# A change to a kernel

A Trainium2 kernel in raw Bass. Each change is traced through the code before it is run; then its result is given, and at the end why.

## The inputs

From the reference program:

~~~python
kernel_name = 'mk_seq_postln_d2_jaxref_r8_a6da7d'
~~~

The reference program's inputs, by name, type and shape:

~~~text
L0_attn_x: float32 [8, 512, 128]
L0_attn_w_qkv: float32 [384, 128]
L0_attn_w_fc: float32 [128, 128]
L0_attn_b_fc: float32 [128]
L0_attn_gamma: float32 [128]
L0_attn_beta: float32 [128]
L0_ffn_ln1_scale: float32 [128]
L0_ffn_ln1_shift: float32 [128]
L0_ffn_wq: float32 [128, 128]
L0_ffn_wk: float32 [128, 128]
L0_ffn_wv: float32 [128, 128]
L0_ffn_wo: float32 [128, 128]
L0_ffn_bo: float32 [128]
L0_ffn_ln2_scale: float32 [128]
L0_ffn_ln2_shift: float32 [128]
L0_ffn_gate_w: float32 [128, 8]
L0_ffn_w1: float32 [8, 128, 256]
L0_ffn_w2: float32 [8, 128, 256]
L0_ffn_w3: float32 [8, 256, 128]
L1_attn_Wq: float32 [128, 128]
L1_attn_Wk: float32 [128, 128]
L1_attn_Wv: float32 [128, 128]
L1_attn_Wr: float32 [128, 128]
L1_attn_u_bias: float32 [16, 8]
L1_attn_v_bias: float32 [16, 8]
L1_ffn_U1: float32 [128, 32]
L1_ffn_V1: float32 [32, 512]
L1_ffn_b1: float32 [512]
L1_ffn_U2: float32 [512, 32]
L1_ffn_V2: float32 [32, 128]
L1_ffn_b2: float32 [128]
~~~

## The kernel

This version passes the check below. Parts that the changes do not touch are left out, as marked.

~~~python
from contextlib import ExitStack
import concourse.bass as bass
from concourse import mybir
F32 = mybir.dt.float32
BF16 = mybir.dt.bfloat16
U32 = mybir.dt.uint32
F32R = mybir.dt.float32r
ACT = mybir.ActivationFunctionType
ALU = mybir.AluOpType
AX_X = mybir.AxisListType.X
P = 128
NB = 8
L = 512
NT = L // P
H = 16
DH = 8
G = 4
NG = H // G
NI = NB * NG
VW = DH + 1
TERMS_Q = (0, 0, 0, 1, 1, 2)
TERMS_K = (0, 1, 2, 0, 1, 0)
SK = DH * len(TERMS_Q)
NE = 8
HID = 256
FF = 512
RANK = 32
EPS = 1e-5
HW = 16
BIG = -1e30
Q = 32
TG = G * NT
W = L + Q
HT = TG // 2
CW = HT * W + P - Q
class Chain:
    def __init__(self, eng, sem, n, per):
        self.eng, self.sem, self.n, self.per, self.k = eng, sem, n, per, 0
    def step(self, ins):
        self.k += 1
        ins.then_inc(self.sem, 1)
        self.eng.wait_ge(self.sem, self.n * self.per + self.k)
    def done(self):
        assert self.k == self.per, (self.k, self.per)
class Semaphores:
    def __init__(self, nc, earlier=None):
        self.nc, self.all = nc, []
        self.earlier = earlier
    def new(self, name):
        self.all.append(self.nc.alloc_semaphore(name))
        return self.all[-1]
    def block(self, ctx):
        if self.earlier is not None:
            self.nc.clear_and_free_semaphores(self.earlier.all)
        return ctx.enter_context(self.nc.Block())
    def finish(self):
        self.nc.clear_and_free_semaphores(self.all)
        self.nc.all_engine_barrier()
def row_on_all(v, width=P):
    return bass.AP(tensor=v.tensor, offset=v.offset, ap=[[0, P], [1, width]])
class Norm:
    def __init__(self, ctx, nc, sems, name):
        self.stats = ctx.enter_context(nc.sbuf_tensor(name + "_stats", [P, NT, 6], F32))
        self.mv = ctx.enter_context(nc.sbuf_tensor(name + "_mv", [P, NT, 2], F32))
        self.rstd = ctx.enter_context(nc.sbuf_tensor(name + "_rstd", [P, NT], F32))
        self.var_eps = ctx.enter_context(nc.sbuf_tensor(name + "_var_eps", [P, NT], F32))
        self.consts = ctx.enter_context(nc.sbuf_tensor(name + "_consts", [P, 2, NT], F32))
        self.consts_set = sems.new(name + "_consts_set")
        self.eps_added = sems.new(name + "_eps_added")
        self.passes = sems.new(name + "_passes")
        self.stats_ready = sems.new(name + "_stats_ready")
        self.var_ready = sems.new(name + "_var_ready")
        self.rstd_ready = sems.new(name + "_rstd_ready")
    def moments(self, dve, x, count):
        for t in range(NT):
            last = dve.bn_stats(self.stats[:, t, :], x[:, t, :])
        last.then_inc(self.stats_ready, 1)
        dve.wait_ge(self.stats_ready, count)
        dve.sem_inc(self.passes, 1)
        for t in range(NT):
            last = dve.bn_aggr(self.mv[:, t, :], self.stats[:, t, :])
        last.then_inc(self.var_ready, 1)
    def root(self, pool, count):
        pool.wait_ge(self.var_ready, count)
        pool.tensor_tensor(self.var_eps[:, :], self.mv[:, :, 1], self.consts[:, 0, :], ALU.add)\
            .then_inc(self.eps_added, 1)
        pool.wait_ge(self.eps_added, count)
        pool.tensor_tensor(self.rstd[:, :], self.var_eps[:, :], self.consts[:, 1, :], ALU.pow)\
            .then_inc(self.rstd_ready, 1)
    def constants(self, pool):
        pool.memset(self.consts[:, 0, :], EPS).then_inc(self.consts_set, 1)
        pool.memset(self.consts[:, 1, :], -0.5).then_inc(self.consts_set, 1)
        pool.wait_ge(self.consts_set, 2)
    def apply(self, dve, out, x, count):
        dve.wait_ge(self.rstd_ready, count)
        for t in range(NT):
            last = dve.tensor_scalar(out[:, t, :], x[:, t, :], self.mv[:, t, 0:1], self.rstd[:, t:t + 1],
                                     ALU.subtract, ALU.mult)
        return last
def phase_attention(nc, sems, x_in, w_qkvT, w_fcT, b_fc, gamma, beta, ident_in, x1_out, z1_out):
    SCALE = P ** -0.5
    with ExitStack() as ctx:
        def sb(name, shape, dt=F32):
            return ctx.enter_context(nc.sbuf_tensor("a_" + name, shape, dt))
        def sem(name):
            return sems.new("a_" + name)
# ... lines 107 to 132 left out
        ps = [ctx.enter_context(nc.psum_tensor(f"a_ps{i}", [P, 512], F32)) for i in range(8)]
# ... lines 134 to 158 left out
        def steps(step, eng):
            with eng.Fori(0, NB // 2 - 1) as it:
                for s in range(2):
                    step(it, s, True)
            for s in range(2):
                step(NB // 2 - 1, s, s == 0)
# ... lines 165 to 190 left out
        def _(pool):
            def add_bfc(n, s, loads):
                pool.wait_ge(x_in_s[s], 16 * loads)
                pool.tensor_tensor(xb[:, s, :, :], x[:, s, :, :], bfc[:, :].unsqueeze(1).broadcast_to([P, NT, P]),
                                   ALU.add).then_inc(xb_ready, 1)
            def add_beta(n, s):
                pool.wait_ge(xT_ps, n + 1)
                pool.tensor_tensor(xbeta[:, s, :, :], x[:, s, :, :],
                                   bet[:, :].unsqueeze(1).broadcast_to([P, NT, P]), ALU.add).then_inc(x_free, 1)
            def step(it, s, ahead):
                n = 2 * it + s
                norm.root(pool, 3 * n + 1)
                if ahead:
                    add_bfc(n + 1, 1 - s, it + 1 + s)
                norm.root(pool, 3 * n + 2)
                norm.root(pool, 3 * n + 3)
                if ahead:
                    add_beta(n + 1, 1 - s)
# ... lines 209 to 212 left out
            steps(step, pool)
        @block.tensor
        def _(pe):
            def front(n, s, loads):
                pe.wait_ge(x_in_s[s], 16 * loads)
                for t in range(NT):
                    last = pe.transpose(ps[0][:, t * P:(t + 1) * P], x[:, s, t, :], ident[:, :])
                last.then_inc(xT_ps, 1)
                pe.wait_ge(xT_sb, n + 1)
                pe.matmul(ps[1][:, :], wqkv[:, 0, :], xT[:, :], start=True, stop=True).then_inc(qk_ps, 1)
                pe.matmul(ps[2][:, :], wqkv[:, 1, :], xT[:, :], start=True, stop=True).then_inc(qk_ps, 1)
# ... lines 224 to 242 left out
            def front(n, s):
                act.wait_ge(xT_ps, n + 1)
                act.activation(xT[:, :], ps[0][:, :], ACT.Copy, accum_out=xsum[:, s:s + 1]).then_inc(xT_sb, 1)
                act.wait_ge(qk_ps, 2 * n + 1)
                act.activation(qT[:, s, :], ps[1][:, :], ACT.Copy).then_inc(q_sb, 1)
                act.wait_ge(qk_ps, 2 * n + 2)
                act.activation(kT[:, s, :], ps[2][:, :], ACT.Copy).then_inc(k_sb, 1)
# ... lines 250 to 270 left out
            def maxima(n, i):
                dve.wait_ge(s_ps, NT * n + i + 1)
                dve.tensor_reduce(mx[:, i:i + 1], ps[4 + i][:, :], AX_X, ALU.max).then_inc(max_ready, 1)
                dve.wait_ge(max_ready, NT * n + i + 1)
                dve.tensor_scalar(negm[:, i:i + 1], mx[:, i:i + 1], -SCALE, None, ALU.mult)\
                    .then_inc(negm_ready, 1)
# ... lines 277 to 315 left out
def phase_project(nc, sems, z_in, scale, shift, w_in, biases, tables, ident_in, stacks_out, v9_out, name,
                  positions=None):
    NC = len(w_in) - 1
    with ExitStack() as ctx:
        def sb(nm, shape, dt=F32):
            return ctx.enter_context(nc.sbuf_tensor(f"{name}_{nm}", shape, dt))
        def sem(nm):
            return sems.new(f"{name}_{nm}")
# ... lines 324 to 334 left out
        ps_zT = ctx.enter_context(nc.psum_tensor(f"{name}_ps_zT", [P, L], F32))
        ps_c = [ctx.enter_context(nc.psum_tensor(f"{name}_ps_c{c}", [P, L], F32)) for c in range(NC)]
        ps_v = ctx.enter_context(nc.psum_tensor(f"{name}_ps_v", [P, NT * P], F32))
        if positions is not None:
# ... lines 339 to 343 left out
            ps_r = ctx.enter_context(nc.psum_tensor(f"{name}_ps_r", [P, 2, L], F32))
# ... lines 345 to 366 left out
        NSP = NC - 1
        STORES = 16 * len(TERMS_Q) * NSP
        POOL_STORES = 16 * len(TERMS_Q)
        block = sems.block(ctx)
        def term_stores(eng, n, s, c, signal):
            parts = (part1, part2, part3)
            for t, which in enumerate(tables[c]):
                dst = stacks_out[c][n, DH * t:DH * t + DH, :, :].rearrange("d h n -> h d n")
                eng.dma_start(dst, parts[which][:, s, c, :]).then_inc(signal, 16)
        @block.sync
        def _(sp):
# ... lines 378 to 408 left out
        def _(pool):
# ... lines 410 to 426 left out
            if positions is not None:
                pool.wait_ge(r_stored, 16 * len(TERMS_K))
        @block.tensor
        def _(pe):
            pe.wait_ge(consts, n_const)
# ... lines 432 to 509 left out
def phase_causal(nc, sems, q_stacks, k_stacks, v9_in, mask_in, maskT_in, ident_in, ctx_out):
    SCALE = DH ** -0.5
    M0 = 64
    TILES = ((0,), (1, 3), (2,))
    OFF = {0: 0, 1: 512, 3: 896, 2: 1024}
    WIDTH = {0: 512, 1: 384, 2: 256, 3: 128}
    NTILE = len(TILES)
    SLOTS = 4
    ROUNDS = NI // SLOTS
    with ExitStack() as ctx:
        def sb(name, shape, dt=F32):
            return ctx.enter_context(nc.sbuf_tensor("c_" + name, shape, dt))
        def sem(name):
            return sems.new("c_" + name)
        def bank(name):
            return ctx.enter_context(nc.psum_tensor("c_" + name, [P, 512], F32))
# ... lines 526 to 559 left out
        def load(eng, n, s):
            b, g = n // NG, n % NG
            eng.dma_start(q[0:SK, s, :, :], q_stacks.rearrange("b r (g h) t -> b g r h t", h=G)[b, g])\
                .then_inc(loaded[s], 16)
            eng.dma_start(k[0:SK, s, :, :], k_stacks.rearrange("b r (g h) t -> b g r h t", h=G)[b, g])\
                .then_inc(loaded[s], 16)
            eng.dma_start(v9[:, s, :, :], v9_in.rearrange("b p t (g v) -> b g p t v", g=NG)[b, g])\
                .then_inc(loaded[s], 16)
        def load_maxima(eng, s):
            for r in range(2):
                eng.dma_start(q[M0 + r:M0 + r + 1, s, :, :], mrow[:, s % 2, r, :]).then_inc(m_loaded[s], 16)
        def steps(step, eng):
            with eng.Fori(0, ROUNDS - 1) as it:
                for s in range(SLOTS):
                    step(it, s, SLOTS)
            for s in range(SLOTS):
                step(ROUNDS - 1, s, SLOTS - 1 - s)
        @block.sync
        def _(sp):
            def step(it, s, left):
# ... lines 580 to 587 left out
                for b in range(NT):
                    sp.dma_start(ctx_out[n, :, :, b * P:(b + 1) * P].rearrange("h r i -> r h i"),
                                 osb[32 * b:32 * b + VW, s % 2, :, :]).then_inc(stored[s % 2], 16)
            for dst, src in ((mask32, mask_in), (maskT32, maskT_in), (ident, ident_in)):
                sp.dma_start(dst[:, :], src).then_inc(consts, 16)
            sp.wait_ge(preset, 2)
            sp.wait_ge(minus_ones, 1)
# ... lines 595 to 607 left out
        def _(pool):
            pool.wait_ge(preset, 1)
            pool.memset(k[M0:M0 + 2, :, :, :], -1.0).then_inc(minus_ones, 1)
        @block.tensor
        def _(pe):
            def row_tile(n, s, h, b):
# ... lines 614 to 622 left out
            def turn_maxima(n, s):
                pe.wait_ge(max_read, G * NT * (n + 1))
                pe.transpose(ps_m[0:G * NT, 0:P], mx[:, s % 2, :], ident[:, :]).then_inc(m_ps, 1)
# ... lines 626 to 681 left out
            def exponentials(n, h):
                act.wait_ge(head_done, G * n + h + 1)
                for c, blocks in enumerate(TILES):
                    width = sum(WIDTH[j] for j in blocks)
                    act.wait_ge(keys_ps, NTILE * (G * n + h) + c + 1)
                    act.activation(probs[:, h % 2, OFF[blocks[0]]:OFF[blocks[0]] + width],
                                   ps_keys[c][:, 0:width], ACT.Exp, scale=SCALE)\
                        .then_inc(exp_done, 1)
# ... lines 690 to 705 left out
            def maxima(n, s, m):
                dve.wait_ge(rows_ps, G * NT * n + m + 1)
                dve.tensor_reduce(mx[:, s % 2, m:m + 1], ps_rows[m % 3][:, 0:(m % NT + 1) * P], AX_X, ALU.max)\
                    .then_inc(max_read, 1)
            def split_maxima(n, s):
                dve.wait_ge(m_ps, n + 1)
                dve.tensor_copy(mrow[:, s % 2, 0, :], ps_m[0:G * NT, 0:P]).then_inc(m_first, 1)
                dve.wait_ge(m_first, n + 1)
                dve.tensor_tensor(mrow[:, s % 2, 1, :], ps_m[0:G * NT, 0:P], mrow[:, s % 2, 0, :], ALU.subtract)\
                    .then_inc(m_split, 1)
            def step(it, s, left):
                n = SLOTS * it + s
                for m in range(G * NT if left >= 2 else 0):
                    maxima(n + 2, s, m)
                    if m == NT - 1:
                        split_maxima(n + 1, s + 1)
                if left == 1:
                    split_maxima(n + 1, s + 1)
# ... lines 724 to 736 left out
def phase_merge(nc, sems, ctx_in, x_in, w_in, b_in, base_out, z_out, inverted, name):
    with ExitStack() as ctx:
        def sb(nm, shape, dt=F32):
            return ctx.enter_context(nc.sbuf_tensor(f"{name}_{nm}", shape, dt))
        def sem(nm):
            return sems.new(f"{name}_{nm}")
# ... lines 743 to 755 left out
        ps = [ctx.enter_context(nc.psum_tensor(f"{name}_ps{i}", [P, L], F32)) for i in range(2)]
# ... lines 757 to 772 left out
        def load(eng, n, s):
            sums = ctx_in.rearrange("(b g) h r t -> b g h r t", g=NG)[n].rearrange("g h r t -> (g h) r t")
            eng.dma_start(num[:, s, :], sums[:, 0:DH, :]).then_inc(loaded[s], 16)
            eng.dma_start(inv[:, s, :], inverted[n].broadcast_to([H, DH, L])).then_inc(loaded[s], 16)
        def load_x(eng, n, s):
            eng.dma_start(x[:, s, :, :], x_in[n]).then_inc(x_loaded[s], 16)
        def steps(step, eng):
            with eng.Fori(0, NB // 2 - 1) as it:
                for s in range(2):
                    step(it, s, True)
            for s in range(2):
                step(NB // 2 - 1, s, s == 0)
# ... lines 785 to 813 left out
        def _(act):
            with act.Fori(0, NB // 2) as it:
                for s in range(2):
                    n = 2 * it + s
                    if base_out is not None:
                        act.wait_ge(base_ready, n + 1)
                        act.dma_start(base_out[n], base[:, s, :, :]).then_inc(stored[s], 16)
                    act.wait_ge(z_ready, n + 1)
                    act.dma_start(z_out[n], z[:, s, :, :]).then_inc(stored[s], 16)
        @block.gpsimd
        def _(pool):
            def add_bias(n, s, loads):
                pool.wait_ge(x_loaded[s], 16 * loads)
                pool.wait_ge(xa_ready, n + 1)
                pool.tensor_tensor(xb[:, s, :, :], x[:, s, :, :],
                                   bo[:, :].unsqueeze(1).broadcast_to([P, NT, P]), ALU.add).then_inc(xb_ready, 1)
            def step(it, s, ahead):
                n = 2 * it + s
                norm.root(pool, n + 1)
                if base_out is not None:
                    pool.wait_ge(stored[s], n_out * (it + 1))
                    pool.tensor_tensor(base[:, s, :, :], xa[:, s, :, :], x[:, s, :, :], ALU.add)\
                        .then_inc(base_ready, 1)
                if b_in is not None and ahead:
                    add_bias(n + 1, 1 - s, it + 1 + s)
# ... lines 839 to 842 left out
            steps(step, pool)
        @block.tensor
        def _(pe):
            pe.wait_ge(consts, n_const)
# ... lines 847 to 857 left out
            def divide(n, s, loads):
                dve.wait_ge(loaded[s], 32 * loads)
                dve.tensor_tensor(cT[:, s, :], num[:, s, :], inv[:, s, :], ALU.mult).then_inc(cT_ready, 1)
# ... lines 861 to 881 left out
def phase_experts(nc, sems, z_in, base_in, scale, shift, gate_in, w1_in, w2_in, w3_in, iota_in, ident_in,
                  weights_out, x_out):
    with ExitStack() as ctx:
        def sb(name, shape, dt=F32):
            return ctx.enter_context(nc.sbuf_tensor("e_" + name, shape, dt))
        def sem(name):
            return sems.new("e_" + name)
        KH = HID // P
# ... lines 890 to 921 left out
        ps_t = ctx.enter_context(nc.psum_tensor("e_ps_t", [P, L], F32))
        ps_s = ctx.enter_context(nc.psum_tensor("e_ps_s", [P, 512], F32))
        ps_a = ctx.enter_context(nc.psum_tensor("e_ps_a", [P, KH, L], F32))
        ps_b = ctx.enter_context(nc.psum_tensor("e_ps_b", [P, KH, L], F32))
        ps_o = [ctx.enter_context(nc.psum_tensor(f"e_ps_o{i}", [P, L], F32)) for i in range(2)]
# ... lines 927 to 963 left out
        def steps(step, eng):
            for s in range(2):
                step(0, s, s == 0, True)
            with eng.Fori(0, NB // 2 - 2) as it:
                for s in range(2):
                    step(it + 1, s, False, True)
            for s in range(2):
                step(NB // 2 - 1, s, False, s == 0)
        @block.sync
        def _(sp):
            def load_z(n, s):
                sp.dma_start(z[:, s, :, :], z_in[n]).then_inc(z_loaded[s], 16)
            def load_base(n, s):
                sp.dma_start(base[:, s, :, :], base_in[n]).then_inc(base_loaded[s], 16)
            def spread_weights(n, s):
                sp.wait_ge(rows_sb, n + 1)
                sp.dma_start(weights_out[n].rearrange("o (e t) -> (o e) t", e=NE), weight_rows[:, :])\
                    .then_inc(rows_stored, 16)
                sp.wait_ge(rows_stored, 16 * (n + 1))
                sp.dma_start(weight_all[:, s, :, :].rearrange("p e t -> p (e t)"),
                             weights_out[n].broadcast_to([P, NE * L])).then_inc(weights_loaded[s], 16)
            def store(n, s):
                sp.wait_ge(x_ready, n + 1)
                sp.dma_start(x_out[n], xo[:, s, :, :]).then_inc(stored[s], 16)
# ... lines 988 to 1021 left out
        def _(pool):
            def low_product(m, e):
                pool.wait_ge(gu_high, m + 1)
                pool.tensor_tensor(gu_halves[1][:, e % 4, :, :], weighed[:, e % 2, :, :],
                                   gu_halves[0][:, e % 4, :, :], ALU.subtract).then_inc(gu_low, 1)
            def low_tokens(n, s):
                pool.wait_ge(hT_high, n + 1)
                pool.tensor_tensor(hT_halves[1][:, s, :], hT[:, s, :], hT_halves[0][:, s, :],
                                   ALU.subtract).then_inc(hT_low, 1)
            def step(it, s, first, ahead):
                n = 2 * it + s
                for e in range(NE):
                    if e + 2 < NE or ahead:
                        low_product(NE * n + e + 2, (e + 2) % NE)
                    if e == 0 and ahead:
                        low_tokens(n + 1, 1 - s)
                    if e == 3 and not first:
                        norm.root(pool, n)
# ... lines 1040 to 1047 left out
            norm.root(pool, NB)
        @block.tensor
        def _(pe):
            HALVES = ((0, 0), (0, 1), (1, 0))
# ... lines 1052 to 1061 left out
            def turn_weights(n):
                pe.wait_ge(weight_ready, n + 1)
                for t in range(NT):
                    last = pe.transpose(ps_s[0:NE, t * P:(t + 1) * P], weight[:, t, :], ident[:, :])
                last.then_inc(rows_ps, 1)
            def turn_sums(n):
                pe.wait_ge(yT_sb, n + 1)
                for t in range(NT):
                    last = pe.transpose(ps_t[:, t * P:(t + 1) * P], yT[:, t * P:(t + 1) * P], ident[:, :])
                last.then_inc(y_ps, 1)
            def up(w, ps, e, s, ready):
                for k in range(KH):
                    for i, (a, b) in enumerate(HALVES):
                        last = pe.matmul(ps[:, k, :], w[a][:, e, k * P:(k + 1) * P], hT_halves[b][:, s, :],
                                         start=(i == 0), stop=(i == 2))
                last.then_inc(ready, 1)
            def ups(n, s, e):
                m = NE * n + e
                pe.wait_ge(silu_sb, m + 1)
                up(w1_halves, ps_a, e, s, a_ps)
                pe.wait_ge(gu_sb, m + 1)
                up(w2_halves, ps_b, e, s, b_ps)
            def down(m, s, e):
                pe.wait_ge(gu_low, m + 1)
                for k in range(KH):
                    for i, (a, b) in enumerate(HALVES):
                        last = pe.matmul(ps_o[s][:, :], w3_halves[a][:, e, k * P:(k + 1) * P],
                                         gu_halves[b][:, e % 4, k, :], start=(e == 0 and k == 0 and i == 0),
                                         stop=(e == NE - 1 and k == KH - 1 and i == 2))
                last.then_inc(o_ps, 1)
# ... lines 1092 to 1121 left out
            def turn(n, s):
                act.wait_ge(zT_ps, n + 1)
                act.activation(hT[:, s, :], ps_t[:, :], ACT.Identity, bias=sc[:, 1:2], scale=sc[:, 0:1])\
                    .then_inc(hT_sb, 1)
            def weigh(n):
                act.wait_ge(diff_ready, n + 1)
                act.activation(pr[:, 0, :], diff[:, :], ACT.Sigmoid, scale=-1.0).then_inc(pr_ready, 1)
                act.activation(pr[:, 1, :], diff[:, :], ACT.Sigmoid).then_inc(pr_ready, 1)
            def activate(m):
                act.wait_ge(a_ps, m + 1)
                act.wait_ge(gu_sb, m + 1)
                act.activation(silu[:, :, :], ps_a[:, :, :], ACT.Silu).then_inc(silu_sb, 1)
            def high_product(m, e):
                if not isinstance(m, int) or m >= 4:
                    act.wait_ge(o_ps, m - 3)
                act.wait_ge(weighed_sb, m + 1)
                act.activation(gu_halves[0][:, e % 4, :, :], weighed[:, e % 2, :, :], ACT.Copy).then_inc(gu_high, 1)
            def take_sums(n, s):
                act.wait_ge(o_ps, NE * (n + 1))
                act.activation(yT[:, :], ps_o[s][:, :], ACT.Copy).then_inc(yT_sb, 1)
# ... lines 1142 to 1190 left out
            def take_rows(n):
                dve.wait_ge(rows_ps, n + 1)
                dve.tensor_copy(weight_rows[:, :], ps_s[0:NE, 0:L]).then_inc(rows_sb, 1)
            def high(out, x, ready):
                dve.tensor_copy(out, x).then_inc(ready, 1)
            def high_tokens(n, s):
                dve.wait_ge(hT_sb, n + 1)
                high(hT_halves[0][:, s, :], hT[:, s, :], hT_high)
# ... lines 1199 to 1211 left out
            def add_base(n, s, loads):
                dve.wait_ge(y_ps, n + 1)
                dve.wait_ge(base_loaded[s], 16 * loads)
                dve.tensor_tensor(acc[:, :, :], ps_t[:, :].rearrange("p (t d) -> p t d", t=NT), base[:, s, :, :],
                                  ALU.add).then_inc(acc_ready, 1)
                dve.wait_ge(acc_ready, n + 1)
                norm.moments(dve, acc, n + 1)
            def finish(n, s, stores):
                dve.wait_ge(stored[s], 16 * stores)
                norm.apply(dve, xo[:, s, :, :], acc, n + 1).then_inc(x_ready, 1)
# ... lines 1222 to 1258 left out
def phase_last(nc, sems, x_in, u1T_in, v1_in, b1_in, u2_in, v2_in, b2_in, ident_in, out):
    KF = FF // P
    assert KF * RANK == P
    with ExitStack() as ctx:
        def sb(name, shape, dt=F32):
            return ctx.enter_context(nc.sbuf_tensor("f_" + name, shape, dt))
        def sem(name):
            return sems.new("f_" + name)
# ... lines 1267 to 1282 left out
        ps_xT = ctx.enter_context(nc.psum_tensor("f_ps_xT", [P, L], F32))
        ps_h = [ctx.enter_context(nc.psum_tensor(f"f_ps_h{i}", [P, L], F32)) for i in range(KF)]
        ps_q = ctx.enter_context(nc.psum_tensor("f_ps_q", [P, L], F32))
        ps_y = ctx.enter_context(nc.psum_tensor("f_ps_y", [P, L], F32))
# ... lines 1287 to 1301 left out
        N_CONST = 16 * (6 + KF)
        block = sems.block(ctx)
        def steps(step, eng):
            with eng.Fori(0, NB // 2 - 1) as it:
                for s in range(2):
                    step(it, s, 2)
            for s in range(2):
                step(NB // 2 - 1, s, 1 - s)
        @block.sync
        def _(sp):
            for s in range(2):
                sp.dma_start(x[:, s, :, :], x_in[s]).then_inc(loaded[s], 16)
            sp.dma_start(ident[:, :], ident_in).then_inc(consts, 16)
            sp.dma_start(b1[:, :], b1_in).then_inc(consts, 16)
            sp.dma_start(u2[:, :, :], u2_in.rearrange("(k p) r -> p k r", p=P)).then_inc(consts, 16)
            sp.dma_start(u1T[:, :], u1T_in).then_inc(consts, 16)
            sp.dma_start(v1[:, :], v1_in).then_inc(consts, 16)
            sp.dma_start(b2[:, :], row_on_all(b2_in)).then_inc(consts, 16)
            for k in range(KF):
                sp.dma_start(v2[RANK * k:RANK * k + RANK, :], v2_in).then_inc(consts, 16)
            for s in range(2):
                sp.sem_inc(stored[s], 16)
            def load(n, s):
                sp.wait_ge(xb_ready, n - 1)
                sp.dma_start(x[:, s, :, :], x_in[n]).then_inc(loaded[s], 16)
            def store(n, s):
                sp.wait_ge(out_ready, n + 1)
                sp.dma_start(out[n].rearrange("(t p) d -> p t d", p=P), y[:, s, :, :]).then_inc(stored[s], 16)
            for s in range(2):
                load(2 + s, s)
            with sp.Fori(0, NB // 2 - 2) as it:
                for s in range(2):
                    load(2 * it + 4 + s, s)
                    store(2 * it + s, s)
            for n in range(NB - 4, NB):
                store(n, n % 2)
            for s in range(2):
                sp.wait_ge(stored[s], 16 * (NB // 2 + 1))
        @block.gpsimd
        def _(pool):
            def add_b2(n, s):
                pool.wait_ge(xT_ps, n + 1)
                pool.tensor_tensor(xb[:, n, :, :], x[:, s, :, :],
                                   b2[:, :].unsqueeze(1).broadcast_to([P, NT, P]), ALU.add).then_inc(xb_ready, 1)
            def step(it, s, left):
                n = 2 * it + s
                if left >= 2:
                    add_b2(n + 2, s)
                norm.root(pool, n + 1)
            norm.constants(pool)
            pool.wait_ge(consts, N_CONST)
            add_b2(0, 0)
            add_b2(1, 1)
            steps(step, pool)
        @block.tensor
        def _(pe):
            def turn(n, s, loads):
                pe.wait_ge(loaded[s], 16 * loads)
                for t in range(NT):
                    last = pe.transpose(ps_xT[:, t * P:(t + 1) * P], x[:, s, t, :], ident[:, :])
                last.then_inc(xT_ps, 1)
            def hidden(n, s):
                pe.wait_ge(xT_sb, n + 1)
                for k in range(KF):
                    pe.matmul(ps_h[k][:, :], uv[:, k * P:(k + 1) * P], xT[:, s, :], start=True, stop=True)\
                        .then_inc(h_ps, 1)
            def reduced(n):
                pe.wait_ge(h_sb, KF * (n + 1))
                for k in range(KF):
                    last = pe.matmul(ps_q[RANK * k:RANK * k + RANK, :], u2[:, k, :], hT[:, k, :],
                                     start=True, stop=True)
                last.then_inc(q_ps, 1)
            def step(it, s, left):
                n = 2 * it + s
                if left >= 1:
                    hidden(n + 1, 1 - s)
                if left >= 2:
                    turn(n + 2, s, it + 2)
                pe.wait_ge(q_sb, n + 1)
                pe.wait_ge(y_read, n + 1)
                for t in range(NT):
                    last = pe.matmul(ps_y[:, t * P:(t + 1) * P], qT[:, t * P:(t + 1) * P], v2[:, :],
                                     start=True, stop=True)
                last.then_inc(y_ps, 1)
                if left >= 1:
                    reduced(n + 1)
            pe.wait_ge(consts, N_CONST)
            turn(0, 0, 1)
            pe.wait_ge(xT_sb, 1)
            turn(1, 1, 1)
            pe.matmul(ps_h[0][:, :], u1T[:, :], v1[:, :], start=True, stop=True).then_inc(uv_ps, 1)
            pe.wait_ge(uv_sb, 1)
            hidden(0, 0)
            reduced(0)
            steps(step, pe)
        @block.scalar
        def _(act):
            def gelus(n):
                for k in range(KF):
                    act.wait_ge(h_ps, KF * n + k + 1)
                    act.activation(hT[:, k, :], ps_h[k][:, :], ACT.Gelu_apprx_tanh, bias=b1[:, k:k + 1])\
                        .then_inc(h_sb, 1)
            act.wait_ge(consts, N_CONST)
            gelus(0)
            with act.Fori(1, NB) as n:
                gelus(n)
        @block.vector
        def _(dve):
            def turned(n, s):
                dve.wait_ge(xT_ps, n + 1)
                dve.tensor_copy(xT[:, s, :], ps_xT[:, :]).then_inc(xT_sb, 1)
            def copy_reduced(n):
                dve.wait_ge(q_ps, n + 1)
                dve.tensor_copy(qT[:, :], ps_q[:, :]).then_inc(q_sb, 1)
            def step(it, s, left):
                n = 2 * it + s
                if left >= 2:
                    turned(n + 2, s)
                dve.wait_ge(y_ps, n + 1)
                dve.wait_ge(xb_ready, n + 1)
                dve.tensor_tensor(t1[:, s, :, :], ps_y[:, :].rearrange("p (t d) -> p t d", t=NT),
                                  xb[:, n, :, :], ALU.add).then_inc(y_read, 1)
                if left >= 1:
                    copy_reduced(n + 1)
                dve.wait_ge(y_read, n + 2)
                norm.moments(dve, t1[:, s, :, :], n + 1)
                dve.wait_ge(stored[s], 16 * (it + 1))
                norm.apply(dve, y[:, s, :, :], t1[:, s, :, :], n + 1).then_inc(out_ready, 1)
            dve.sem_inc(y_read, 1)
            turned(0, 0)
            turned(1, 1)
            dve.wait_ge(uv_ps, 1)
            dve.tensor_copy(uv[:, :], ps_h[0][:, :]).then_inc(uv_sb, 1)
            copy_reduced(0)
            steps(step, dve)
def phase_relative(nc, sems, qu_stacks, qv_stacks, k_stacks, v9_in, r_stack, ident_in, skew_dram, ctx_out):
    SCALE = DH ** -0.5
    BANK = 512
    NBK = -(-CW // BANK)
    BANKS = 3
    STEP = 4
    ROWS = 64
    LOWEST = -3.0e38
    assert NBK == HT + 1 and NBK % BANKS == 0 and STEP == NG
    with ExitStack() as ctx:
        def sb(name, shape, dt=F32):
            return ctx.enter_context(nc.sbuf_tensor("r_" + name, shape, dt))
        def sem(name):
            return sems.new("r_" + name)
        def bank(name):
            return ctx.enter_context(nc.psum_tensor("r_" + name, [P, 512], F32))
        qu = sb("qu", [P, 2, G, L], BF16)
        k = sb("k", [P, 2, G, L], BF16)
        qv = sb("qv", [P, G, L + 2], BF16)
        r = sb("r", [P, NG // 2, G, 2 * L], BF16)
        v9 = sb("v9", [P, 2, NT, G * VW])
        ident = sb("ident", [P, P])
        wide = sb("wide", [P, 2, 2, CW])
        shifted = sb("shifted", [P, 2, TG, L])
        mx = sb("mx", [P, TG])
        probs = sb("probs", [P, 2, NT, L])
        osb = sb("osb", [P, G, P])
        ps_wide = [bank(f"ps_wide{i}") for i in range(BANKS)]
        ps_ac = [bank("ps_ac0"), bank("ps_ac1")]
        ps_keys = [bank("ps_keys0"), bank("ps_keys1")]
        ps_out = bank("ps_out")
        consts = sem("consts")
        pad_set = sem("pad_set")
        loaded = [sem("loaded0"), sem("loaded1")]
        qv_loaded = [sem("qv_loaded0"), sem("qv_loaded1")]
        r_loaded = sem("r_loaded")
        wide_ps = sem("wide_ps")
        wide_sb = sem("wide_sb")
        sent = [[sem(f"sent{s}{c}") for c in range(2)] for s in range(2)]
        skewed = [[sem(f"skewed{s}{c}") for c in range(2)] for s in range(2)]
        ac_ps = sem("ac_ps")
        ac_used = sem("ac_used")
        marks = sem("marks")
        bank_marks = sem("bank_marks")
        s_ready = sem("scores_ready")
        keys_ps = sem("keys_ps")
        exp_done = sem("exp_done")
        head_done = sem("head_done")
        out_sb = sem("out_sb")
        stored = sem("stored")
        block = sems.block(ctx)
        def steps(step, eng):
            for j in range(STEP):
                step(0, j, j == 0, 4)
            with eng.Fori(1, NB - 1) as it:
                for j in range(STEP):
                    step(it, j, False, 4)
            for j in range(STEP):
                step(NB - 1, j, False, STEP - 1 - j)
        def uses(it, j):
            return (STEP // 2) * it + j // 2 + 1
        @block.sync
        def _(sp):
            def load(it, j):
                for dst, src in ((qu, qu_stacks), (k, k_stacks)):
                    sp.dma_start(dst[0:SK, j % 2, :, :],
                                 src.rearrange("b r (g h) t -> b g r h t", h=G)[it, j]).then_inc(loaded[j % 2], 16)
                sp.dma_start(v9[:, j % 2, :, :], v9_in.rearrange("b p t (g v) -> b g p t v", g=NG)[it, j])\
                    .then_inc(loaded[j % 2], 16)
            def load_queries(it, j):
                at = ROWS * (j % 2)
                sp.dma_start(qv[at:at + SK, :, 0:L], qv_stacks.rearrange("b r (g h) t -> b g r h t", h=G)[it, j])\
                    .then_inc(qv_loaded[j % 2], 16)
            def send(it, j, c):
                sp.wait_ge(wide_sb, 2 * NBK * (STEP * it + j) + NBK * (c + 1))
                dst = skew_dram[j % 2][c]
                sp.dma_start(bass.AP(tensor=dst.tensor, offset=dst.offset, ap=[[CW, P], [1, CW]]),
                             wide[:, j % 2, c, :]).then_inc(sent[j % 2][c], 16)
            def fetch(it, j, c):
                sp.wait_ge(sent[j % 2][c], 16 * uses(it, j))
                src = skew_dram[j % 2][c]
                sp.dma_start(shifted[:, j % 2, HT * c:HT * (c + 1), :],
                             bass.AP(tensor=src.tensor, offset=src.offset + P - 1, ap=[[CW - 1, P], [W, HT], [1, L]]))\
                    .then_inc(skewed[j % 2][c], 16)
            def after(it, j, by):
                return it + (j + by) // STEP, (j + by) % STEP
            def step(it, j, first, left):
                n = STEP * it + j
                if left >= 1:
                    sp.wait_ge(head_done, G * n + 2)
                    load(*after(it, j, 1))
                if not first:
                    store(n - 1)
                if left >= 1:
                    if not first:
                        sp.wait_ge(keys_ps, TG * n)
                    fetch(*after(it, j, 1), 1)
                if left >= 2:
                    send(*after(it, j, 2), 0)
                    sp.wait_ge(keys_ps, TG * n + HT)
                    fetch(*after(it, j, 2), 0)
                    send(*after(it, j, 2), 1)
                if left >= 4:
                    load_queries(*after(it, j, 4))
            def store(n):
                sp.wait_ge(out_sb, n + 2)
                for b in range(NT):
                    sp.dma_start(ctx_out[n, :, :, b * P:(b + 1) * P].rearrange("h r i -> r h i"),
                                 osb[Q * b:Q * b + VW, :, :]).then_inc(stored, 16)
            load_queries(0, 0)
            load_queries(0, 1)
            sp.dma_start(ident[:, :], ident_in).then_inc(consts, 16)
            for s in range(2):
                sp.dma_start(r[ROWS * s:ROWS * s + SK, :, :, :],
                             r_stack.rearrange("r (o g h) t -> g r o h t", g=2, h=G)[s]).then_inc(r_loaded, 16)
            sp.wait_ge(pad_set, 3)
            load(0, 0)
            sp.sem_inc(stored, 64)
            for c in range(2):
                send(0, 0, c)
                fetch(0, 0, c)
            sp.wait_ge(wide_ps, 2 * NBK)
            load_queries(0, 2)
            send(0, 1, 0)
            fetch(0, 1, 0)
            send(0, 1, 1)
            sp.wait_ge(wide_ps, 4 * NBK)
            load_queries(0, 3)
            steps(step, sp)
            store(NI - 1)
            for s in range(2):
                sp.wait_ge(loaded[s], 48 * (NI // 2))
                sp.wait_ge(qv_loaded[s], 16 * (NI // 2))
                for c in range(2):
                    sp.wait_ge(sent[s][c], 16 * (NI // 2))
                    sp.wait_ge(skewed[s][c], 16 * (NI // 2))
            sp.wait_ge(r_loaded, 32)
            sp.wait_ge(stored, 64 * (NI + 1))
        @block.tensor
        def _(pe):
            def wide_bank(n, g, s, c, bk):
                ps = ps_wide[bk % BANKS]
                turn = 2 * NBK * n + NBK * c + bk
                if not isinstance(turn, int) or turn >= BANKS:
                    pe.wait_ge(wide_sb, turn - (BANKS - 1))
                    pe.sem_inc(bank_marks, 1)
                lo, hi = BANK * bk, min(BANK * bk + BANK, CW)
                rows = slice(ROWS * s, ROWS * s + SK)
                for v in range(HT):
                    u = HT * c + v
                    h, b = u // NT, u % NT
                    for a in range(P // Q):
                        q0 = b * P + a * Q
                        start = W * v + P - Q - Q * a
                        split = start + q0 + Q
                        for one, frm, to in ((0, start, split), (1, split, start + W)):
                            frm, to = max(frm, lo), min(to, hi)
                            if frm < to:
                                at = frm - start + L - Q - q0
                                last = pe.matmul(ps[Q * a:Q * a + Q, frm - lo:to - lo],
                                                 qv[rows, h, q0 + one:q0 + one + Q],
                                                 r[rows, g // 2, h, at:at + to - frm],
                                                 start=True, stop=True, skip_group_check=True)
                last.then_inc(wide_ps, 1)
            def content_tile(n, s, u):
                h, b = u // NT, u % NT
                pe.wait_ge(ac_used, TG * n + u + 1)
                pe.matmul(ps_ac[u % 2][:, :], qu[:, s, h, b * P:(b + 1) * P], k[:, s, h, :], start=True, stop=True)\
                    .then_inc(ac_ps, 1)
            def turn_tile(n, s, u):
                pe.wait_ge(s_ready, TG * n + u + 1)
                pe.wait_ge(exp_done, TG * n + u + 1)
                for j in range(NT):
                    last = pe.transpose(ps_keys[u % 2][:, j * P:(j + 1) * P],
                                        shifted[:, s, u, j * P:(j + 1) * P], ident[:, :])
                last.then_inc(keys_ps, 1)
            def value_head(n, s, h):
                pe.wait_ge(exp_done, TG * n + NT * (h + 1) + 2)
                if h == 0:
                    pe.wait_ge(out_sb, n + 1)
                for j in range(NT):
                    for b in range(NT):
                        last = pe.matmul(ps_out[Q * b:Q * b + VW, h * P:(h + 1) * P],
                                         v9[:, s, j, h * VW:(h + 1) * VW], probs[:, h % 2, j, b * P:(b + 1) * P],
                                         start=(j == 0), stop=(j == NT - 1), skip_group_check=True)
                last.then_inc(head_done, 1)
            def step(it, j, first, left):
                n, s = STEP * it + j, j % 2
                for u in range(TG):
                    if u + 2 < TG:
                        content_tile(n, s, u + 2)
                    elif left >= 1:
                        if u + 2 == TG:
                            pe.wait_ge(loaded[1 - s], 48 * uses(it + (j + 1) // STEP, (j + 1) % STEP))
                        content_tile(n + 1, 1 - s, u + 2 - TG)
                    turn_tile(n, s, u)
                    if left >= 2:
                        if u == 0:
                            pe.wait_ge(qv_loaded[s], 16 * (uses(it, j) + 1))
                        wide_bank(n + 2, (j + 2) % NG, s, u // HT, u % HT)
                        if u % HT == HT - 1:
                            wide_bank(n + 2, (j + 2) % NG, s, u // HT, HT)
                    if u == 1 and not first:
                        value_head(n - 1, 1 - s, G - 1)
                    if u % NT == 1 and u > NT:
                        value_head(n, s, u // NT - 1)
            pe.wait_ge(consts, 16)
            for ps in (ps_out, *ps_wide):
                for j in range(NT):
                    last = pe.transpose(ps[:, j * P:(j + 1) * P], ident[:, :], ident[:, :])
            pe.wait_ge(pad_set, 3)
            pe.wait_ge(r_loaded, 32)
            for n in range(2):
                pe.wait_ge(qv_loaded[n], 16)
                for c in range(2):
                    for bk in range(NBK):
                        wide_bank(n, n, n, c, bk)
            pe.wait_ge(loaded[0], 48)
            content_tile(0, 0, 0)
            content_tile(0, 0, 1)
            steps(step, pe)
            value_head(NI - 1, 1, G - 1)
        @block.scalar
        def _(act):
            def copy_wide(n, s, c, bk):
                act.wait_ge(wide_ps, 2 * NBK * n + NBK * c + bk + 1)
                lo, hi = BANK * bk, min(BANK * bk + BANK, CW)
                act.activation(wide[:, s, c, lo:hi], ps_wide[bk % BANKS][:, 0:hi - lo], ACT.Copy).then_inc(wide_sb, 1)
            def take_sums(n):
                act.wait_ge(head_done, G * (n + 1) + 2)
                act.wait_ge(stored, 64 * (n + 1))
                act.activation(osb[:, :, :].rearrange("p h i -> p (h i)"), ps_out[:, :], ACT.Copy)\
                    .then_inc(out_sb, 1)
            def step(it, j, first, left):
                n, s = STEP * it + j, j % 2
                for u in range(TG):
                    h, b = u // NT, u % NT
                    if b == 0:
                        act.wait_ge(head_done, G * n + h + 1)
                    act.wait_ge(keys_ps, TG * n + u + 1)
                    act.activation(probs[:, h % 2, :, b * P:(b + 1) * P],
                                   ps_keys[u % 2][:, :].rearrange("p (j i) -> p j i", j=NT), ACT.Exp,
                                   scale=SCALE).then_inc(exp_done, 1)
                    if left >= 2:
                        c, bk = u // HT, u % HT
                        if bk == 0:
                            act.wait_ge(sent[s][c], 16 * uses(it, j))
                        copy_wide(n + 2, s, c, bk)
                        if bk == HT - 1:
                            copy_wide(n + 2, s, c, HT)
                    if u == 2 and not first:
                        take_sums(n - 1)
            act.sem_inc(exp_done, 2)
            act.sem_inc(out_sb, 1)
            for n in range(2):
                for c in range(2):
                    for bk in range(NBK):
                        copy_wide(n, n, c, bk)
            steps(step, act)
            take_sums(NI - 1)
        @block.vector
        def _(dve):
            def step(it, j, first, left):
                n, s = STEP * it + j, j % 2
                for u in range(TG):
                    if u % HT == 0:
                        dve.wait_ge(skewed[s][u // HT], 16 * uses(it, j))
                    dve.wait_ge(ac_ps, TG * n + u + 1)
                    dve.sem_inc(marks, 1)
                    dve.tensor_tensor_reduce(out=shifted[:, s, u, :], in0=ps_ac[u % 2][:, :],
                                             in1=shifted[:, s, u, :], scale=1.0, scalar=LOWEST,
                                             op0=ALU.add, op1=ALU.max, accum_out=mx[:, u:u + 1])\
                        .then_inc(ac_used, 1)
                    take_maximum(n, s, u)
            def take_maximum(n, s, u):
                dve.wait_ge(ac_used, TG * n + u + 3)
                dve.tensor_scalar(shifted[:, s, u, :], shifted[:, s, u, :], mx[:, u:u + 1], None,
                                  ALU.subtract).then_inc(s_ready, 1)
            dve.memset(qv[:, :, L:L + 2], 0.0).then_inc(pad_set, 1)
            for stack in (qu, k):
                dve.memset(stack[:, :, :, :].rearrange("p s h t -> p (s h t)").bitcast(F32), 0.0)\
                    .then_inc(pad_set, 1)
            dve.sem_inc(head_done, 2)
            dve.sem_inc(ac_used, 2)
            steps(step, dve)
def program(nc, x, w_qkvT, w_fcT, b_fc, gamma, beta, ln1_scale, ln1_shift, wq, wk, wv, wo, bo, ln2_scale,
            ln2_shift, gate_w, w1, w2, w3, rel_wqT, rel_wkT, rel_wvT, rel_wrT, u_bias, v_bias, u1T, v1, b1, u2,
            v2, b2, ident, mask, maskT, iota, positions, half, out):
    def dram(name, shape, dt=F32):
        return nc.dram_tensor(name, shape, dt, kind="Internal").ap()
    tokens = (NB, P, NT, P)
    x1, z1, base, z2, x2, x3 = (dram(name, tokens) for name in ("x1", "z1", "base", "z2", "x2", "x3"))
    stacks = [dram(f"stack{i}", (NB, SK, H, L), BF16) for i in range(5)]
    v9 = [dram(f"v9_{i}", (NB, P, NT, H * VW)) for i in range(2)]
    sums = [dram(f"sums{i}", (NI, G, VW, L)) for i in range(2)]
    inverted = [dram(f"inverted{i}", (NB, H, 1, L)) for i in range(2)]
    weights = dram("weights", (NB, 1, NE * L))
    r_stack = dram("r_stack", (SK, H, 2 * L), BF16)
    skew = [[dram(f"skew{s}_{c}", (P * CW,)) for c in range(2)] for s in range(2)]
    sems = Semaphores(nc)
    phase_attention(nc, sems, x, w_qkvT, w_fcT, b_fc, gamma, beta, ident, x1, z1)
    sems = Semaphores(nc, sems)
    phase_project(nc, sems, z1, ln1_scale, ln1_shift, [wq, wk, wv], [None, None], [TERMS_Q, TERMS_K], ident,
                  stacks[0:2], v9[0], "b", (rel_wrT, positions, r_stack))
    sems = Semaphores(nc, sems)
    phase_causal(nc, sems, stacks[0], stacks[1], v9[0], mask, maskT, ident, sums[0])
    sems = Semaphores(nc, sems)
    phase_merge(nc, sems, sums[0], x1, wo, bo, base, z2, inverted[0], "m")
    sems = Semaphores(nc, sems)
    phase_experts(nc, sems, z2, base, ln2_scale, ln2_shift, gate_w, w1, w2, w3, iota, ident, weights, x2)
    sems = Semaphores(nc, sems)
    phase_project(nc, sems, x2, None, None, [rel_wqT, rel_wqT, rel_wkT, rel_wvT], [u_bias, v_bias, None],
                  [TERMS_Q, TERMS_Q, TERMS_K], ident, stacks[2:5], v9[1], "d")
    sems = Semaphores(nc, sems)
    phase_relative(nc, sems, stacks[2], stacks[3], stacks[4], v9[1], r_stack, ident, skew, sums[1])
    sems = Semaphores(nc, sems)
    phase_merge(nc, sems, sums[1], x2, ident, None, None, x3, inverted[1], "n")
    sems = Semaphores(nc, sems)
    phase_last(nc, sems, x3, u1T, v1, b1, u2, v2, b2, ident, out)
    sems.finish()
_PLAIN = ("L0_attn_x", "L0_attn_b_fc", "L0_attn_gamma", "L0_attn_beta", "L0_ffn_ln1_scale", "L0_ffn_ln1_shift",
          "L0_ffn_wq", "L0_ffn_wk", "L0_ffn_wv", "L0_ffn_wo", "L0_ffn_bo", "L0_ffn_ln2_scale",
          "L0_ffn_ln2_shift", "L0_ffn_gate_w", "L0_ffn_w1", "L0_ffn_w2", "L0_ffn_w3", "L1_ffn_V1",
          "L1_ffn_U2", "L1_ffn_V2", "L1_ffn_b2")
_TURNED = ("L0_attn_w_qkv", "L0_attn_w_fc", "L1_attn_Wq", "L1_attn_Wk", "L1_attn_Wv", "L1_attn_Wr",
           "L1_ffn_U1")
_FLAT = ("L1_attn_u_bias", "L1_attn_v_bias")
_ORDER = ("L0_attn_x", "L0_attn_w_qkv", "L0_attn_w_fc", "L0_attn_b_fc", "L0_attn_gamma", "L0_attn_beta",
          "L0_ffn_ln1_scale", "L0_ffn_ln1_shift", "L0_ffn_wq", "L0_ffn_wk", "L0_ffn_wv", "L0_ffn_wo",
          "L0_ffn_bo", "L0_ffn_ln2_scale", "L0_ffn_ln2_shift", "L0_ffn_gate_w", "L0_ffn_w1", "L0_ffn_w2",
          "L0_ffn_w3", "L1_attn_Wq", "L1_attn_Wk", "L1_attn_Wv", "L1_attn_Wr", "L1_attn_u_bias",
          "L1_attn_v_bias", "L1_ffn_U1", "L1_ffn_V1", "L1_ffn_b1", "L1_ffn_U2", "L1_ffn_V2", "L1_ffn_b2",
          "ident", "mask", "maskT", "iota", "positions", "half")
def constants():
    import numpy as np
    i = np.arange(P)
    mask = np.where(i[None, :] > i[:, None], np.float32(BIG), np.float32(0))
    freq = (np.float32(1) / np.float32(10000) ** (np.arange(0, P, 2, dtype=np.float32) / np.float32(P)))
    angle = np.arange(-(L - 1), L, dtype=np.float32)[:, None] * freq.astype(np.float32)[None, :]
    r = np.zeros((2 * L - 1, P), np.float32)
    r[:, 0::2] = np.sin(angle)
    r[:, 1::2] = np.cos(angle)
    rows = np.zeros((2 * L, P), np.float32)
    rows[0:L] = r[L - 1:]
    rows[L + 1:] = r[:L - 1]
    upper = np.arange(L) % (2 * HW) >= HW
    half = np.where(np.arange(2 * SK)[:, None] >= SK, upper, ~upper).astype(np.float32)
    return {"ident": np.eye(P, dtype=np.float32), "mask": mask, "maskT": np.ascontiguousarray(mask.T),
            "iota": np.arange(NE, dtype=np.float32), "positions": np.ascontiguousarray(rows.T),
            "half": half}
def kernel(**inputs):
    import numpy as _np
    import concourse.bacc as _bacc
    from concourse import mybir as _mybir
    from concourse.bass_utils import run_bass_kernel_spmd as _run
    laid = dict(constants())
    for name in _PLAIN:
        laid[name] = _np.ascontiguousarray(inputs[name])
    for name in _TURNED:
        laid[name] = _np.ascontiguousarray(_np.asarray(inputs[name]).T)
    for name in _FLAT:
        laid[name] = _np.ascontiguousarray(inputs[name]).reshape(P)
    laid["L1_ffn_b1"] = _np.ascontiguousarray(_np.asarray(inputs["L1_ffn_b1"]).reshape(FF // P, P).T)
    nc = _bacc.Bacc("TRN2", target_bir_lowering=False, num_devices=1)
    arrays, args = {}, []
    for name in _ORDER:
        a = laid[name]
        arrays[f"in_{name}_dram"] = a
        args.append(nc.dram_tensor(f"in_{name}_dram", a.shape, _mybir.dt.from_np(a.dtype),
                                   kind="ExternalInput").ap())
    args.append(nc.dram_tensor("out_0_dram", (NB, L, P), F32, kind="ExternalOutput").ap())
    program(nc, *args)
    r = _run(nc, [arrays], core_ids=[0])
    return r.results[0]["out_0_dram"]
~~~

## The check

Each version is built for the chip and then run in the instruction-level simulator with its race detector on. The run must end, and the outputs must be finite and agree with the reference within bounds. A version can fail by a data race, a semaphore race, a deadlock, NaN or inf, wrong values, a read of memory that it has not written, or a refusal by the build. The simulator fills memory that was never written with NaN and refuses most reads of bytes that still belong to an earlier tile.

## Change 1, to the kernel above

~~~diff
--- before.py
+++ after.py
@@ -1507,11 +1507,6 @@
                 at = ROWS * (j % 2)
                 sp.dma_start(qv[at:at + SK, :, 0:L], qv_stacks.rearrange("b r (g h) t -> b g r h t", h=G)[it, j])\
                     .then_inc(qv_loaded[j % 2], 16)
-            def send(it, j, c):
-                sp.wait_ge(wide_sb, 2 * NBK * (STEP * it + j) + NBK * (c + 1))
-                dst = skew_dram[j % 2][c]
-                sp.dma_start(bass.AP(tensor=dst.tensor, offset=dst.offset, ap=[[CW, P], [1, CW]]),
-                             wide[:, j % 2, c, :]).then_inc(sent[j % 2][c], 16)
             def fetch(it, j, c):
                 sp.wait_ge(sent[j % 2][c], 16 * uses(it, j))
                 src = skew_dram[j % 2][c]
@@ -1532,10 +1527,8 @@
                         sp.wait_ge(keys_ps, TG * n)
                     fetch(*after(it, j, 1), 1)
                 if left >= 2:
-                    send(*after(it, j, 2), 0)
                     sp.wait_ge(keys_ps, TG * n + HT)
                     fetch(*after(it, j, 2), 0)
-                    send(*after(it, j, 2), 1)
                 if left >= 4:
                     load_queries(*after(it, j, 4))
             def store(n):
@@ -1553,13 +1546,10 @@
             load(0, 0)
             sp.sem_inc(stored, 64)
             for c in range(2):
-                send(0, 0, c)
                 fetch(0, 0, c)
             sp.wait_ge(wide_ps, 2 * NBK)
             load_queries(0, 2)
-            send(0, 1, 0)
             fetch(0, 1, 0)
-            send(0, 1, 1)
             sp.wait_ge(wide_ps, 4 * NBK)
             load_queries(0, 3)
             steps(step, sp)
@@ -1662,6 +1652,11 @@
                 act.wait_ge(wide_ps, 2 * NBK * n + NBK * c + bk + 1)
                 lo, hi = BANK * bk, min(BANK * bk + BANK, CW)
                 act.activation(wide[:, s, c, lo:hi], ps_wide[bk % BANKS][:, 0:hi - lo], ACT.Copy).then_inc(wide_sb, 1)
+            def send(n, s, c):
+                act.wait_ge(wide_sb, 2 * NBK * n + NBK * (c + 1))
+                dst = skew_dram[s][c]
+                act.dma_start(bass.AP(tensor=dst.tensor, offset=dst.offset, ap=[[CW, P], [1, CW]]),
+                              wide[:, s, c, :]).then_inc(sent[s][c], 16)
             def take_sums(n):
                 act.wait_ge(head_done, G * (n + 1) + 2)
                 act.wait_ge(stored, 64 * (n + 1))
@@ -1684,6 +1679,7 @@
                         copy_wide(n + 2, s, c, bk)
                         if bk == HT - 1:
                             copy_wide(n + 2, s, c, HT)
+                            send(n + 2, s, c)
                     if u == 2 and not first:
                         take_sums(n - 1)
             act.sem_inc(exp_done, 2)
@@ -1692,6 +1688,7 @@
                 for c in range(2):
                     for bk in range(NBK):
                         copy_wide(n, n, c, bk)
+                    send(n, n, c)
             steps(step, act)
             take_sums(NI - 1)
         @block.vector
~~~

### Trace

1. The hunks, in order.
- Hunk 1 removes `send` from the SP block: a wait on `wide_sb`, then a DMA `wide[:, j%2, c, :]` to DRAM `skew_dram[j%2][c]`, adding 16 to `sent[j%2][c]`.
- Hunk 2 removes both sends of item n+2 from SP's `step`; they stood around `sp.wait_ge(keys_ps, TG*n + HT)` and the fetch of half 0.
- Hunk 3 removes SP's prologue sends (0,0,c), (0,1,0), (0,1,1).
- Hunk 4 adds `send(n, s, c)` to the ACT block with the same wait, access pattern and semaphore.
- Hunk 5 calls `send(n+2, s, c)` after the last `copy_wide` of each half.
- Hunk 6 calls `send(n, n, c)` in ACT's prologue for n = 0, 1.

2. Constants. TG = 16, W = 544, HT = 8, CW = 8·544 + 96 = 4448, NBK = 9, STEP = 4, NI = 32. `uses(it, j)` = 2·it + j//2 + 1, which is n//2 + 1.

3. Is the new DMA legal? The source is SBUF, the destination DRAM, both fp32, 128 rows of 4448 contiguous elements, no cast and no transpose. The Trainium skill, "DMA: Bandwidth & Descriptors", gives plain copies to the SP and ACT queues alike. `dst` is chosen by the Python integers s and c, so the address is static. No space is added.

4. Is `wide` complete when the send reads it? `act.wait_ge(wide_sb, 2*NBK*n + NBK*(c+1))` asks for 9, 18, 27, 36 in the prologue. At step 0 it asks 18·2+9 = 45 and 54, and at step 29 (item 31) 567 and 576. Each `copy_wide` adds 1 on completion and the send follows the ninth copy, so the value is exactly the count issued so far. The wait is met by ACT's own copies and cannot block for ever.

5. Is `wide` overwritten during a send? `act.wait_ge(sent[s][c], 16*uses(it, j))` stands before bank 0 of item n+2 and needs the send of item n. Step 0 needs 16, from the prologue send of item 0, earlier in ACT's stream. Step 2 needs 32, from the send of item 2 in step 0. That wait covers it.

6. Totals and counts on `sent`. Each `sent[s][c]` receives one prologue send plus 15 from steps 0 to 29 of its parity: 16 sends, 256, matching `16 * (NI // 2)`. A second send on the same semaphore is issued only after ACT has waited for the first, so one DMA is in flight per semaphore. The read-after-write on DRAM stays closed by `sp.wait_ge(sent..., 16*uses)` in `fetch`.

7. What went with the removed block? The printed wait moved along, but the position in SP's stream did not. The send of item n+2 overwrites `skew_dram[s][c]`, which the fetch of item n reads. Question: what now orders fetch (n, c) complete before send (n+2, c)? Only DVE waits on `skewed[s][c]` inside the loop: `if u % HT == 0: dve.wait_ge(skewed[s][u // HT], 16*uses)`, at u = 0 and u = 8 of its step n. The Trainium skill, "DMA: Bandwidth & Descriptors", warns that queue order does not order DMAs and only the full completion count does, so a chain must run from that DVE wait to ACT.

8. Half c = 0, step n = 0. SP fetches (0, 0) in its prologue, raising `skewed[0][0]` to 16. DVE waits for 16 at u = 0, then the reduce, then `take_maximum` increments `s_ready` to 1. PE's `turn_tile` has `pe.wait_ge(s_ready, TG*n + u + 1)` and increments `keys_ps` on its last transpose. ACT has `act.wait_ge(keys_ps, TG*n + u + 1)` at every u. The send (2, 0) is issued at u = 7, after `keys_ps` ≥ 8, which needs `s_ready` ≥ 8, issued by DVE after its u = 0 wait. The chain is whole.

9. Half c = 1, step n = 0. The send (2, 1) is issued at u = 15, after `keys_ps` ≥ 16, hence `s_ready` ≥ 16, hence after DVE's wait on `skewed[0][1]` ≥ 16 at u = 8. The fetch has fully landed by then.

10. Other trips. Step 1, s = 1: fetch (1, 0) is in SP's prologue and fetch (1, 1) in SP's step 0. ACT sends (3, 0) after `keys_ps` ≥ 24 and (3, 1) after ≥ 32, behind DVE's waits for 16 on `skewed[1][c]`. Step 14 (it = 3, j = 2, uses = 8): DVE waits for 128, ACT sends (16, c) after `keys_ps` ≥ 232 and 240. Step 29 (it = 7, j = 1, left = 2, uses = 15): DVE waits for 240, sends (31, c) follow 472 and 480. Steps 30 and 31 send nothing. Prologue sends are the first writes to their DRAM buffers and have no earlier reader.

11. Can a wait on `sent` be overtaken by the next increment? SP's `fetch` waits for 16·uses of item n. The next increment of that semaphore comes from send (n+2, c), which by steps 8 to 10 follows the completion of the fetch issued behind that wait. ACT's own wait at `bk == 0` precedes the send in program order. Both waits are ordered before the next increment.

12. What did SP lose with the `wide_sb` waits?
- `fetch(n+2, 0)` writes `shifted[:, s, 0:8]`. It keeps `keys_ps` ≥ 16n+8 (transposes of tiles 0 to 7 done, DVE done before them), and it waits on `sent`, whose DMA follows `wide_sb` ≥ 18(n+2)+9.
- `load_queries(n+4)` overwrites `qv` rows `ROWS*s..`, read by all 18 `wide_bank` calls of item n+2. Before the change, `send(*after(it, j, 2), 1)` stood just above it and waited for `wide_sb` ≥ 18(n+2)+18, meaning all banks of both halves were computed and copied.
- That wait is gone. SP now holds only `keys_ps` ≥ 16n+8 and `sent[s][0]`, which imply `wide_sb` ≥ 18(n+2)+9: half 0 only.

13. Following it at step 0 (left = 4). SP passes `keys_ps` ≥ 8 and `sent[0][0]` ≥ 32, fetches, and at once issues `load_queries(1, 0)` into `qv[0:48, :, 0:512]`. PE at u = 8 to 15 runs `wide_bank(2, 2, 0, 1, bk)`, reading `qv[0:48, h, ...]` for h = 2, 3. The earlier SP waits in that step are `head_done` ≥ 2 (preset by DVE) and `wide_ps` ≥ 36 from the prologue; neither covers turns 45 to 53. PE waits on `qv_loaded[0]` ≥ 32 only at u = 0, which item 2's load met. Nothing orders the DMA write of item 4's queries with these matmul reads, in either direction. The same gap recurs in every step with left ≥ 4, n = 0 to 27. The prologue loads stay guarded by `wide_ps` ≥ 18 and ≥ 36.

14. Deadlock? ACT's added waits depend on its own copies, and SP's waits on `sent` depend on ACT's u = 7 and u = 15 of a step, which need only fetches SP issued earlier. No cycle appears. The parts left out belong to other phases and decide nothing here.

15. Weighing. The DRAM reuse, the `wide` reuse, counts and legality close. The unordered pair on SBUF `qv`, between `load_queries` of item 4 and PE's half-1 `wide_bank` reads of item 2, is missing its order on every schedule and is met in step 0 of `phase_relative`, before any wrong value reaches an output. The forecast is a data race.

Verdict before the run: it fails with a data race (chance of passing: 3 in 100).

### Result

The version failed with a data race.

~~~text
RaceCondition: Single-core race (core 0)
WRITE(r_qv) without proper synchronization with prior op READ(r_qv) which is PE instruction #5499, but this WRITE is only synchronized with PE instructions through #5493. The current op is SDMA packets on HWDGE queue of SP (qSPDynamicHW) engines 0,1,2,3,4,5,6,7,8,9,10,11,12,13,14,15 (#621 on engine 0).
Prior Instruction I-8617 :  PE Matmult out=[dt.float32@r_ps_wide0_set+96:[[512, 32], [1, 32]]] in=[dt.bfloat16@r_r_set+6624:[[8192, 48], [1, 32]], dt.bfloat16@r_qv_set+1028:[[2056, 48], [1, 32]]] start_tensor_calc=True stop_tensor_calc=True tile_size=(64, 32) tile_position=(0, 0) 
Current Instruction I-7572 :  SP DMACopy out=[dt.bfloat16@r_qv_set:[[2056, 48], [514, 4], [1, 512]]] in=[dt.bfloat16@stack3_set+393216:[[8192, 48], [512, 4], [1, 512]]] queue=qSPDynamicHW mode=Copy oob_is_err=True cce_op=AluOpType.bypass single_packet=False ant_dge_precooked=True  update:S[r_qv_loaded0]+=16
~~~

## Trying a fix

Step 13 found this fault: the DMA write of `r_qv` is `load_queries` of item 4, and PE #5499 is a half-1 `wide_bank` matmul of item 2. SP's order reaches only #5493. The repair must cover all 18 banks, so `wide_ps` must reach `2 * NBK * (n + 3)`.

~~~diff
--- before.py
+++ after.py
@@ -1531,4 +1531,5 @@
                     fetch(*after(it, j, 2), 0)
                 if left >= 4:
+                    sp.wait_ge(wide_ps, 2 * NBK * (n + 3))
                     load_queries(*after(it, j, 4))
             def store(n):
~~~

At step 0 the wait asks for 54, the increment of turn 53, after the last read of item 2's queries; it also puts the next `qv_loaded` increment after PE's wait. The removed SP wait needed the later copy of the same bank, so no new deadlock is expected. The sends stay on ACT. The remaining risk is an ordering fault that the first race hid. Chance of passing: 92 in 100.

The patched version passed the check.

The pass confirms that the missing order was the `load_queries` reuse of `qv`, and no hidden fault shows; the patched version was not run on a chip. It cures the fault and keeps every send on ACT. "so `wide_ps` must reach" is too strong: `wide_sb` at the same count would do. SP's later loads and stores now wait for PE's bank 54 at step 0. The prologue's two reloads of `qv`, `load_queries(0, 2)` and `load_queries(0, 3)`, already wait for `wide_ps`.

## Why change 1 failed

The rule is that engines run in parallel and synchronize only through semaphores (the Trainium skill, "Trainium Architecture — The Big Picture"). Before the change, the `wide_sb` wait inside `send(*after(it, j, 2), 1)` protected `load_queries`: ACT copies a bank only after PE has finished it.

A chip is exposed too: item 4's queries can land while PE still reads item 2's, giving wrong position scores (not run).

The trace in hindsight. Steps 12 and 13 decided it.

Step 12's "SP now holds only `keys_ps` ≥ 16n+8 and `sent[s][0]`" is too narrow: SP also waits on `head_done` ≥ 4n+2, `sent[1-s][1]` and, after step 0, `out_sb` ≥ n+1. Step 13's "The earlier SP waits in that step are" omits `sent[1][1]` ≥ 16, which implies `wide_sb` ≥ 36. None reaches half 1 of item n+2, so the finding stands. Step 14's "need only fetches SP issued earlier" is also too narrow: ACT's sends stand behind PE's waits on `qv_loaded` (u = 0) and, for half 1, `loaded` (u = 14), and behind the wait on `stored` in `take_sums` (u = 2). SP issues those loads and stores before it waits on the send concerned, so there is still no cycle.

The patched version keeps ACT's sends unchanged, and its pass agrees in the simulator with steps 4 to 11. It also ends, with one wait more on SP than step 14 weighed. No step rested on left-out lines.

To carry over. When a DMA and its wait move from one engine's queue to another, list every instruction that followed the wait in the old queue and check which buffer reuse it was also guarding, here a reload of an SBUF buffer that matmuls still read.
